# Moving the output projection, gating and key sums of the last pipeline steps to other points and PSUM banks

A Trainium2 kernel in raw Bass, reviewed for correctness before it was run.

## The reference

~~~python
import numpy as np
import jax
import jax.numpy as jnp
def _softmax(x, axis=-1):
    return jax.nn.softmax(x, axis=axis)
def _gelu(x):
    return jax.nn.gelu(x, approximate=True)
def _silu(x):
    return jax.nn.silu(x)
def _sigmoid(x):
    return jax.nn.sigmoid(x)
def _layernorm(x, axis=-1, eps=1e-05):
    m = jnp.mean(x, axis=axis, keepdims=True)
    v = jnp.var(x, axis=axis, keepdims=True)
    return (x - m) / jnp.sqrt(v + eps)
def _scatter_add(tgt, idx, src, axis=0):
    return tgt.at[idx].add(src)
def _segment_sum(src, seg, n):
    return jax.ops.segment_sum(src, seg, n)
kernel_name = 'mk_cond_resid_d1_seqx_r2_f433bc'
def setup_inputs(seed: int=0):
    np.random.seed(seed)
    _w = jnp.asarray
    def _rec_inputs():
        import jax
        import jax.numpy as jnp
        _rk = jax.random.key(seed)
        x = 7.22e-05 + 1 * jax.random.normal(jax.random.fold_in(_rk, 1), (16, 512, 512), jnp.float32)
        _lenS = 512 - jax.random.randint(jax.random.fold_in(_rk, 7), (16,), 0, max(1, 512 // 4) + 1, jnp.int32)
        _lenS2 = 512 - jax.random.randint(jax.random.fold_in(_rk, 8), (16,), 0, max(1, 512 // 4) + 1, jnp.int32)
        cond_1024 = 0.00782532 + 1.00527 * jax.random.normal(jax.random.fold_in(_rk, 11), (16, 512), jnp.float32)
        return (x, cond_1024)
    x, cond_1024 = _rec_inputs()
    def _L0_cond_setup():
        import jax, jax.numpy as jnp
        import numpy as np
        EPS = 1e-06
        HEADS = 16
        def _layernorm(x, weight=None):
            mu = jnp.mean(x, axis=-1, keepdims=True)
            var = jnp.var(x, axis=-1, keepdims=True)
            y = (x - mu) / jnp.sqrt(var + EPS)
            return y if weight is None else y * weight
        def _apply_rope(x, position):
            e = x.shape[-1]
            t = x.shape[-2]
            x_rope, x_pass = (x[..., :e // 2], x[..., e // 2:])
            xr = x_rope.reshape(*x_rope.shape[:-1], -1, 2)
            pos = position[:t].reshape(1, 1, t, -1, 2)
            cos, sin = (pos[..., 0], pos[..., 1])
            x0, x1 = (xr[..., 0], xr[..., 1])
            rot = jnp.stack([x0 * cos - x1 * sin, x1 * cos + x0 * sin], axis=-1)
            rot = rot.reshape(*rot.shape[:-2], -1)
            return jnp.concatenate([rot.astype(x.dtype), x_pass], axis=-1)
        key = jax.random.key(seed)
        ks = jax.random.split(key, 8)
        B, T, D, TD = (8, 512, 512, 512)
        e = D // HEADS
        s = 0.02
        return {'x': jax.random.normal(ks[0], (B, T, D), jnp.float32), 'time': jax.random.normal(ks[1], (B, 1, TD), jnp.float32), 'position': jax.random.normal(ks[2], (T, e // 4, 2), jnp.float32), 'mod_w': jax.random.normal(ks[3], (TD, 3 * D), jnp.float32) * s, 'mod_b': jax.random.normal(ks[4], (3 * D,), jnp.float32) * s, 'w_qkv': jax.random.normal(ks[5], (D, 3 * D), jnp.float32) * s, 'w_out': jax.random.normal(ks[6], (D, D), jnp.float32) * s, 'q_norm_w': jnp.ones((e,), jnp.float32), 'k_norm_w': jnp.ones((e,), jnp.float32)}
    _L0_cond_all = _L0_cond_setup()
    _L0_cond_in = {k: v for k, v in _L0_cond_all.items() if k in ('position', 'mod_w', 'mod_b', 'w_qkv', 'w_out', 'q_norm_w', 'k_norm_w')}
    del _L0_cond_all
    return {'x': x, 'cond_1024': cond_1024, 'L0_cond_position': _L0_cond_in['position'], 'L0_cond_mod_w': _L0_cond_in['mod_w'], 'L0_cond_mod_b': _L0_cond_in['mod_b'], 'L0_cond_w_qkv': _L0_cond_in['w_qkv'], 'L0_cond_w_out': _L0_cond_in['w_out'], 'L0_cond_q_norm_w': _L0_cond_in['q_norm_w'], 'L0_cond_k_norm_w': _L0_cond_in['k_norm_w']}
def reference(x, cond_1024, L0_cond_position, L0_cond_mod_w, L0_cond_mod_b, L0_cond_w_qkv, L0_cond_w_out, L0_cond_q_norm_w, L0_cond_k_norm_w):
    import jax
    import jax.numpy as jnp
    def _L0_cond_ref(x, time, position, mod_w, mod_b, w_qkv, w_out, q_norm_w, k_norm_w):
        import jax, jax.numpy as jnp
        import numpy as np
        EPS = 1e-06
        HEADS = 16
        def _layernorm(x, weight=None):
            mu = jnp.mean(x, axis=-1, keepdims=True)
            var = jnp.var(x, axis=-1, keepdims=True)
            y = (x - mu) / jnp.sqrt(var + EPS)
            return y if weight is None else y * weight
        def _apply_rope(x, position):
            e = x.shape[-1]
            t = x.shape[-2]
            x_rope, x_pass = (x[..., :e // 2], x[..., e // 2:])
            xr = x_rope.reshape(*x_rope.shape[:-1], -1, 2)
            pos = position[:t].reshape(1, 1, t, -1, 2)
            cos, sin = (pos[..., 0], pos[..., 1])
            x0, x1 = (xr[..., 0], xr[..., 1])
            rot = jnp.stack([x0 * cos - x1 * sin, x1 * cos + x0 * sin], axis=-1)
            rot = rot.reshape(*rot.shape[:-2], -1)
            return jnp.concatenate([rot.astype(x.dtype), x_pass], axis=-1)
        B, T, D = x.shape
        H = HEADS
        e = D // H
        h = _layernorm(x)
        mod = jax.nn.silu(time) @ mod_w + mod_b
        shift, scale, gate = jnp.split(mod, 3, axis=-1)
        h = h * (scale + 1.0) + shift
        qkv = (h @ w_qkv).reshape(B, T, 3, H, e).transpose(2, 0, 3, 1, 4)
        q, k, v = (qkv[0], qkv[1], qkv[2])
        q = _apply_rope(_layernorm(q, q_norm_w), position)
        k = _apply_rope(_layernorm(k, k_norm_w), position)
        scores = jnp.einsum('bhqe,bhke->bhqk', q, k) / jnp.sqrt(jnp.asarray(e, q.dtype))
        attn = jax.nn.softmax(scores, axis=-1)
        o = jnp.einsum('bhqk,bhke->bhqe', attn, v)
        o = o.transpose(0, 2, 1, 3).reshape(B, T, D)
        return o @ w_out * gate
    x = x + _L0_cond_ref(x, cond_1024[:, None, :], L0_cond_position, L0_cond_mod_w, L0_cond_mod_b, L0_cond_w_qkv, L0_cond_w_out, L0_cond_q_norm_w, L0_cond_k_norm_w)
    return x
_drawn_inputs = setup_inputs
def setup_inputs(seed=0):
    import zlib
    import numpy as np
    out = dict(_drawn_inputs(seed))
    spreads = {'L0_cond_q_norm_w': (1.0, 0.6), 'L0_cond_k_norm_w': (1.0, 0.6)}
    factors = {'cond_1024': 2.747,
     'L0_cond_position': 4.199,
     'L0_cond_mod_w': 2.69,
     'L0_cond_mod_b': 8.0,
     'L0_cond_w_qkv': 2.695,
     'L0_cond_w_out': 2.688}
    for name, (base, spread) in spreads.items():
        noise = np.random.default_rng([zlib.crc32(name.encode()), seed]).standard_normal(out[name].shape)
        drawn = base * np.exp(spread * noise) if base else spread * noise
        out[name] = jnp.asarray(drawn.astype(out[name].dtype))
    for name, factor in factors.items():
        out[name] = (out[name] * factor).astype(out[name].dtype)
    return out
~~~

## The kernel before

This version passed the check below.

Parts that the change does not touch are left out, as marked.

~~~python
from contextlib import ExitStack
import concourse.bass as bass
from concourse import mybir
ALU = mybir.AluOpType
ACT = mybir.ActivationFunctionType
AX = mybir.AxisListType
F32 = mybir.dt.float32
F32R = mybir.dt.float32r
P = 128
NEWTON = 4
FIRST_TILES = ((0, 1), (1, 4), (4, 6))
FT = 6
def cond_attention_kernel(nc, x, cond, position, mod_w, mod_b, w_qkv, w_out, q_norm_w, k_norm_w, out):
    NB, T, D = x.shape
    E = q_norm_w.shape[0]
    H = D // E
    TT = T // P
    DT = D // P
    HG = P // E
    NG = H // HG
    R = E // 2
    PAIRS = R // 2
    EPS = 1e-6
    SCALE = float(E) ** -0.5
    NT = NB * TT
    NS = NB * NG
    assert TT == 4 and DT == 4 and HG == 4 and NG == 4 and NT == NS
    LAST = NS - 1
    mod_rows = nc.dram_tensor("mod_rows", (NB, 3 * D), F32, kind="Internal").ap()
    x_t = x.rearrange("b (t p) d -> b t p d", p=P)
    out_t = out.rearrange("b (t p) d -> b t p d", p=P)
    def tile(n):
        return 0 <= n < NT
    def group(g):
        return 0 <= g < NS
    def late(s):
        return s > NT - 7
    PROBS_RING = (0, 1, 3, 2)
# ... lines 39 to 42 left out
    with ExitStack() as ctx:
        def sb(name, shape, dt=F32):
            return ctx.enter_context(nc.sbuf_tensor(name, shape, dt))
        def sem(name):
            return ctx.enter_context(nc.semaphore(name))
# ... lines 48 to 86 left out
        SA = ctx.enter_context(nc.psum_tensor("SA", [P, 2, 512], F32))
        SM = ctx.enter_context(nc.psum_tensor("SM", [P, 2, 512], F32))
        MB = ctx.enter_context(nc.psum_tensor("MB", [P, 2, 512], F32))
        O = ctx.enter_context(nc.psum_tensor("O", [P, 512], F32))
        Y = ctx.enter_context(nc.psum_tensor("Y", [P, 512], F32))
# ... lines 92 to 165 left out
        def tile_out(n):
            return oT[:, n % TT, :, :] if (n // TT) % 2 else oT[:, :, n % TT, :]
        def head_rows(i):
            return slice(E * i, E * (i + 1))
        def qm_bank(i):
# ... lines 171 to 175 left out
        def _(sp):
# ... lines 177 to 212 left out
            def load_gate(b):
                if b > 0:
                    sp.wait_ge(y_gated, TT * b)
                sp.dma_start(gate[:], mod_rows[b:b + 1, 2 * D:3 * D].to_broadcast([P, D])).then_inc(ld_gate, 16)
            def load_shift_scale(b):
# ... lines 218 to 258 left out
            for t in range(TT):
                sp.wait_ge(last_added[t], 1)
                sp.dma_start(out_t[NB - 1, t], last_res[t]).then_inc(st_y, 16)
            sp.wait_ge(st_y, 16 * NT)
        @block.tensor
        def _(pe):
            def transpose_x(n):
# ... lines 266 to 271 left out
                for k in range(DT):
                    mm = pe.transpose(SA[:, 1, k * P:(k + 1) * P], x_rows(n)[:, k * P:(k + 1) * P], ident[:])
                mm.then_inc(xT_done, 1)
            def project_part(n, j, bank, first, last):
                x_hi, x_lo = x_buffers(n)
                cols = slice(j * D, (j + 1) * D)
# ... lines 278 to 280 left out
                if last == 3 * DT:
                    mm.then_inc((q_done, k_done, v_done)[j], 1)
            def project(n, j, bank):
                pe.wait_ge(h_hi, n + 1)
                if n < 2:
# ... lines 286 to 291 left out
                project_part(n, j, bank, 2 * DT, 3 * DT)
            def project_out(n, bank, first, last):
                for m in range(first, last):
                    g, (o, w) = m // 3, ((o_hi, wout_hi), (o_hi, wout_lo), (o_lo, wout_hi))[m % 3]
                    mm = pe.matmul(bank, o[:, g, :], w[:, g, :], start=(m == 0), stop=(m == 11))
                if last == 12:
                    mm.then_inc(y_done, 1)
            def project_last(t, first, last):
                bank = last_banks[t]
                for g in range(first, last):
                    for i, (o, w) in enumerate(((last_hi, wout_hi), (last_hi, wout_lo), (last_lo, wout_hi))):
                        mm = pe.matmul(bank, o[g][:, t * P:(t + 1) * P], w[:, g, :],
                                       start=(g == 0 and i == 0), stop=(g == NG - 1 and i == 2))
                if last == NG:
                    mm.then_inc(y_done, 1)
            def transpose_qk(g, j):
                b, i = g // NG, g % NG
                if i == 0:
                    pe.wait_ge(rope_step, 6 * (TT * b + 3) + 3 * (j + 1))
                if g == 0:
                    pe.wait_ge(v_out, TT)
                elif j == 0:
                    pe.wait_ge(max_out, 2 * TT * g)
                for t in range(TT):
                    mm = pe.transpose(MB[:, j, t * P:(t + 1) * P], rows[:, b % 2, t, j, i * P:(i + 1) * P], ident[:])
                mm.then_inc(qkT_done, 1)
            def scores_by_query(g, t):
                n = TT * g + t
# ... lines 320 to 328 left out
                for i in range(HG):
                    r = head_rows(i)
                    mm = pe.matmul(qm_bank(i), qk_hi[r, g % 2, 0, cols], qk_hi[r, g % 2, 1, :], start=True, stop=True)
                mm.then_inc(qm_done, 1)
            def transpose_c(g):
                pe.wait_ge(max_out, 2 * TT * (g + 1))
# ... lines 335 to 338 left out
                for t in range(TT):
                    mm = pe.transpose(SA[:, 0, t * P:(t + 1) * P].bitcast(F32R), cst[:, t, :], ident_r[:])
                mm.then_inc(cT_done, 1)
            def scores_by_key(g, t):
                n = TT * g + t
# ... lines 344 to 348 left out
                if n > 0:
                    pe.wait_ge(s_exp, 2 * n)
                if t == 0 or group(g + 1):
                    pe.wait_ge(max_out, 2 * (n + TT - 1) + 1)
                if t == 2 and tile(g + 6):
                    pe.wait_ge(h_hi, g + 7)
                    pe.wait_ge(h_lo, g + 7)
                cols = slice(t * P, (t + 1) * P)
                ring = g % 2
                for a, c in ((qk_hi, qk_hi), (qk_hi, qk_lo), (qk_lo, qk_hi)):
                    for i in range(HG):
                        r = head_rows(i)
                        pe.matmul(s_bank(i), a[r, ring, 1, cols], c[r, ring, 0, :],
                                  start=(a is qk_hi and c is qk_hi), stop=False)
                for i in range(HG):
                    r = head_rows(i)
                    mm = pe.matmul(s_bank(i), ones_r[r, :], cT[r, :], start=False, stop=True)
                mm.then_inc(s_done, 1)
            def weigh_values(g, t):
                n = TT * g + t
                b = g // NG
                pe.wait_ge(s_exp, 2 * n + 2)
                pe.wait_ge(v_out, TT * b + t + 1)
                if t == 0:
                    if g > 0:
                        pe.wait_ge(o_out, g)
                    else:
                        pe.wait_ge(gate_out, 1)
                for i in range(HG):
                    h = HG * (g % NG) + i
                    mm = pe.matmul(O[head_rows(i), :], vals[:, b % 2, t, E * h:E * (h + 1)],
                                   probs[:, probs_buffer(g, t), i, :],
                                   start=(t == 0), stop=(t == TT - 1), skip_group_check=True)
                mm.then_inc(pv_step, 1)
            def add_over_keys(g):
                if g < LAST - 1:
                    pe.wait_ge(keys_summed, g + 1)
                else:
                    pe.wait_ge(first_added, 16 * (g + 1))
                    pe.wait_ge(second_added, 16 * (g + 1))
                parts = (2,) if g < LAST - 1 else (0, 2)
                for t in parts:
                    for i in range(HG):
                        mm = pe.matmul(Y[head_rows(i), :], ones_r[:, 0:E].bitcast(F32),
                                       probs[:, probs_buffer(g, t), i, :],
                                       start=(t == parts[0]), stop=(t == 2), skip_group_check=True)
                mm.then_inc(ones_done, 1)
            def add_last_sums(t):
                for i in range(HG):
                    mm = pe.matmul(MB[head_rows(i), 0, :], ones_r[:, 0:E].bitcast(F32),
                                   probs[:, probs_buffer(LAST, t), i, :],
                                   start=(t == 0), stop=(t == 3), skip_group_check=True)
                if t == 3:
                    mm.then_inc(ones_done, 1)
            pe.wait_ge(consts, 5)
            pe.wait_ge(silu_ready, 1)
            for c in range(DT):
                mm = pe.transpose(SA[:, 0, c * NB:(c + 1) * NB], silu_sb[:, c * P:(c + 1) * P], ident[0:NB, 0:NB])
            mm.then_inc(siluT_done, 1)
            def modulation_parts(j, bank):
                pe.wait_ge(ld_mod[j], 16)
                for c in range(DT):
                    mm = pe.matmul(bank[head_rows(c), :], siluT[:, c, :], modw_raw[j][:, c, :],
                                   start=True, stop=True, skip_group_check=True)
                mm.then_inc(mod_partial, 1)
            pe.wait_ge(siluT_ready, 1)
            modulation_parts(1, SM[:, 1, :])
            modulation_parts(0, SM[:, 0, :])
            pe.wait_ge(sel_step, 4)
            for j in (1, 0):
                pe.wait_ge(parts_out, 2 - j)
                pe.matmul(MB[:, j, :], sel_first, parts_sb[:, j, :], start=True, stop=True).then_inc(mod_first, 1)
            for j in (1, 0):
                pe.matmul(SM[0:NB, j, :], sel, parts_sb[:, j, :], start=True, stop=True).then_inc(mod_product, 1)
            transpose_x(0)
            project(0, 0, Y[:])
            transpose_x(1)
            project(1, 0, MB[:, 0, :])
            project(0, 2, MB[:, 1, :])
            pe.wait_ge(raw_out, raw_count(0, 0))
            project(0, 1, Y[:])
            transpose_x(2)
            pe.wait_ge(raw_out, raw_count(1, 0))
            project(1, 1, MB[:, 0, :])
            pe.wait_ge(v_out, 1)
            project(2, 0, MB[:, 1, :])
            transpose_x(3)
            pe.wait_ge(raw_out, raw_count(0, 1))
            project(2, 1, Y[:])
            pe.wait_ge(raw_out, raw_count(1, 1))
            project(3, 0, MB[:, 0, :])
            pe.wait_ge(raw_out, raw_count(2, 0))
            project(3, 1, MB[:, 1, :])
            pe.wait_ge(raw_out, raw_count(2, 1))
            project(1, 2, Y[:])
            pe.wait_ge(raw_out, raw_count(3, 0))
            project(2, 2, MB[:, 0, :])
            transpose_x(4)
            pe.wait_ge(raw_out, raw_count(3, 1))
            project(3, 2, MB[:, 1, :])
            modulation_parts(2, O[:])
            pe.wait_ge(v_out, 2)
            project(4, 0, Y[:])
            transpose_x(5)
# ... lines 453 to 464 left out
            project(4, 2, Y[:])
            scores_by_query(0, 2)
            scores_by_query(0, 3)
            pe.wait_ge(ident_ready, 1)
            for s in range(LAST + 1):
                n = s - 5
                transpose_c(s)
                if group(s + 1):
                    transpose_qk(s + 1, 0)
                    transpose_qk(s + 1, 1)
                scores_by_key(s, 0)
                if late(s - 1):
                    weigh_values(s - 1, 3)
                if s > 0 and tile(s + 4):
                    if s > 1:
                        pe.wait_ge(sum_ln, s - 1)
                    if tile(s + 5):
                        pe.wait_ge(raw_out, raw_count(s + 5, 1))
                begun = 5 if s > 0 and not late(s - 1) else 0
                if begun:
                    project_part(s + 4, 2, Y[:], 0, begun)
                if group(s + 1):
                    scores_by_query(s + 1, 0)
                if s > 0 and tile(s + 4):
                    project_part(s + 4, 2, Y[:], begun, 12)
                elif group(s + 1) and n >= 0:
                    pe.wait_ge(o_low, n + 1)
                    pe.wait_ge(sum_ln, s - 1)
                    project_out(n, Y[:], 0, 6)
                if s == LAST:
                    pe.wait_ge(o_low, NT - TT)
                    pe.wait_ge(y_gated, NT - TT - 1)
                    project_out(NT - TT - 1, Y[:], 0, 12)
                scores_by_key(s, 1)
                if late(s):
                    weigh_values(s, 0)
                    if group(s + 1):
                        scores_by_query(s + 1, 1)
                        if tile(s + 4):
                            pe.wait_ge(o_low, n + 1)
                            pe.wait_ge(v_out, s + 5)
                            project_out(n, Y[:], 0, 12)
                        else:
                            project_out(n, Y[:], 6, 12)
                    else:
                        add_last_sums(0)
                        pe.wait_ge(y_gated, NT - TT)
                        add_over_keys(s - 1)
                else:
                    if n >= 0:
                        if n == 0:
                            pe.wait_ge(wout_low, 1)
                        pe.wait_ge(o_low, n + 1)
                        pe.wait_ge(v_out, s + 5)
                        project_out(n, Y[:], 0, 12)
                        transpose_x(s + 6)
                        scores_by_query(s + 1, 1)
                    else:
                        scores_by_query(s + 1, 1)
                        transpose_x(s + 6)
                    weigh_values(s, 0)
                    weigh_values(s, 1)
                    if s > 0:
                        if n >= 0:
                            pe.wait_ge(y_gated, n + 1)
                        else:
                            pe.wait_ge(v_out, s + 5)
                        add_over_keys(s - 1)
                scores_by_key(s, 2)
                if late(s):
                    weigh_values(s, 1)
                    if group(s + 1):
                        scores_by_query(s + 1, 2)
                        pe.wait_ge(y_gated, n + 1)
                        add_over_keys(s - 1)
                    else:
                        add_last_sums(1)
                        pe.wait_ge(last_low, 2)
                        project_last(0, 0, 2)
                else:
                    if s > 0:
                        pe.wait_ge(sum_ln, s)
                    else:
                        pe.wait_ge(v_out, s + 5)
                    pe.wait_ge(h_hi, s + 7)
                    pe.wait_ge(h_lo, s + 7)
                    project_part(s + 6, 0, Y[:], 0, 5)
                    scores_by_query(s + 1, 2)
                    project_part(s + 6, 0, Y[:], 5, 12)
                scores_by_key(s, 3)
                if late(s):
                    weigh_values(s, 2)
                    if group(s + 1):
                        scores_by_query(s + 1, 3)
                        if s == LAST - 1:
                            pe.wait_ge(o_low, NT - TT - 1)
                            pe.wait_ge(sum_ln, s)
                            project_out(NT - TT - 2, Y[:], 0, 12)
                    else:
                        add_last_sums(2)
                        pe.wait_ge(sum_ln, LAST)
                        project_last(1, 0, 2)
                else:
                    pe.wait_ge(raw_out, raw_count(s + 6, 0))
                    project_part(s + 6, 1, Y[:], 0, 8)
                    scores_by_query(s + 1, 3)
                    weigh_values(s, 2)
                    weigh_values(s, 3)
                    project_part(s + 6, 1, Y[:], 8, 12)
            weigh_values(LAST, 3)
            add_last_sums(3)
            pe.wait_ge(last_low, 3)
            project_last(0, 2, 3)
            project_last(1, 2, 3)
            project_last(2, 0, 3)
            project_last(3, 0, 3)
            pe.wait_ge(last_low, NG)
            for t in range(TT):
                project_last(t, 3, 4)
        @block.scalar
        def _(act):
# ... lines 586 to 606 left out
            def guess_roots(n):
                if n >= FT and tile(n):
                    act.wait_ge(x_stats, 2 * (n - FT) + 2)
                act.wait_ge(ss_done, 2 * (n - 1))
                if n > FT:
                    act.wait_ge(x_norm, min(n, NT))
                if n > 2:
                    act.wait_ge(qk_norm, n - 2)
                act.activation(ln_var[:], stats[:, 1:], ACT.Ln, bias=eps[:]).then_inc(root_ln, 1)
                act.wait_ge(root_ln, n - 1)
                act.activation(rstd[:], ln_var[:], ACT.Exp, scale=-0.5).then_inc(root_guess, 1)
            def move_qk(n, j, bank):
                b, t = n // TT, n % TT
                act.wait_ge((q_done, k_done)[j], n + 1)
                if t == 0 and j == 0:
                    if b > 1:
                        act.wait_ge(qkT_done, 2 * NG * (b - 1))
                    elif b == 1:
                        act.wait_ge(mod_partial, 2)
                act.activation(rows[:, b % 2, t, j, :], bank, ACT.Copy).then_inc(raw_out, 1)
            def square(n, j):
                act.wait_ge(raw_out, raw_count(n, j))
                if n > 0 or j > 0:
                    act.wait_ge(ss_done, 2 * n + j)
                act.activation(squares[:], rows[:, (n // TT) % 2, n % TT, j, :], ACT.Square, scale=SCALE
                               ).then_inc(squared, 1)
            def move_v(n, bank):
                b, t = n // TT, n % TT
                act.wait_ge(v_done, n + 1)
                if n == 0:
                    act.wait_ge(parts_out, 2)
                elif n < TT:
                    act.wait_ge(xT_done, 4)
                elif n == TT:
                    act.wait_ge(w_low[2], 1)
                if b > 1:
                    act.wait_ge(pv_step, TT * (NG * (b - 2) + 3) + t + 1)
                act.activation(vals[:, b % 2, t, :], bank, ACT.Copy).then_inc(v_out, 1)
            def move_c(g):
                act.wait_ge(cT_done, g + 1)
# ... lines 647 to 649 left out
            def high_qk(g, j):
                act.wait_ge(qkT_done, 2 * g + j + 1)
                if g == 1:
                    act.wait_ge(v_done, 2)
                elif g > 1:
                    act.wait_ge(s_done, TT * (g - 1))
                if g == 0 and j == 0:
# ... lines 657 to 659 left out
            def move_o(g):
# ... lines 661 to 664 left out
                if b > 0:
                    act.wait_ge(o_low, g - NG + 1)
                act.activation(group_out(g), O[:].rearrange("p (t n) -> p t n", t=TT), ACT.Copy).then_inc(o_out, 1)
            def output_high(n):
                act.wait_ge(o_scaled, NG * (n // TT + 1))
                if n > 0:
                    act.wait_ge(y_done, n)
                act.activation(o_hi[:], tile_out(n), ACT.Copy).then_inc(o_high, 1)
            def log_sums(g, sums):
                act.wait_ge(ones_done, g + 1)
                if g > 0:
                    act.wait_ge(o_scaled, g)
                else:
                    act.wait_ge(parts_out, 3)
                act.activation(sum_inv[:], sums, ACT.Ln).then_inc(sum_ln, 1)
            def inverse_sums(g):
                act.wait_ge(sum_ln, g + 1)
                act.activation(sum_inv[:], sum_inv[:], ACT.Exp, scale=-1.0).then_inc(sum_ready, 1)
            def key_exponentials(g, t, half):
                n = TT * g + t
                if half == 0:
# ... lines 686 to 689 left out
                    elif g > 0 and t == 1:
                        act.wait_ge(pv_step, TT * g)
                        act.wait_ge(second_added, 16 * g)
                    elif g > 0 and g < LAST and t == 2:
                        act.wait_ge(keys_summed, g)
                    elif g > 0:
                        act.wait_ge(ones_done, g)
                    elif t == 0:
                        act.wait_ge(w_low[0], 1)
                    elif t == 1:
                        act.wait_ge(w_low[1], 1)
                    elif t == 2:
                        act.wait_ge(mod_partial, 3)
                    else:
# ... lines 704 to 710 left out
            for j in (1, 0):
                act.wait_ge(mod_first, 2 - j)
                act.activation(shift_scale[:, j, :], MB[:, j, :], ACT.Copy, bias=float(j)).then_inc(mod_out, 1)
            act.wait_ge(w_centred[0], 1)
            weight_high(0)
# ... lines 716 to 728 left out
            square(0, 0)
            move_qk(1, 0, MB[:, 0, :])
            move_v(0, MB[:, 1, :])
            move_qk(0, 1, Y[:])
            square(0, 1)
            x_high(2)
            move_qk(1, 1, MB[:, 0, :])
            guess_roots(2)
            square(1, 0)
            move_qk(2, 0, MB[:, 1, :])
            square(1, 1)
            x_high(3)
# ... lines 741 to 743 left out
            guess_first_roots(2)
            move_qk(3, 0, MB[:, 0, :])
            square(2, 1)
            move_qk(3, 1, MB[:, 1, :])
            guess_roots(4)
            square(3, 0)
            move_v(1, Y[:])
            square(3, 1)
            move_v(2, MB[:, 0, :])
            x_high(4)
            guess_roots(5)
            move_v(3, MB[:, 1, :])
            move_qk(4, 0, Y[:])
            x_high(5)
# ... lines 758 to 762 left out
            act.activation(mod_sb[:, 2, :], O[0:NB, :], ACT.Copy).then_inc(gate_out, 1)
            square(4, 1)
            move_qk(5, 0, Y[:])
            guess_roots(6)
            square(5, 0)
            move_qk(5, 1, SA[:, 0, :])
            move_v(4, Y[:])
            for s in range(LAST + 1):
                if s > 0 and tile(s + 5):
                    move_qk(s + 5, 1, Y[:])
                move_c(s)
                if group(s + 1):
                    high_qk(s + 1, 0)
                    high_qk(s + 1, 1)
                key_exponentials(s, 0, 0)
                key_exponentials(s, 0, 1)
                if s > 0:
                    move_o(s - 1)
                if s == LAST:
                    output_high(NT - TT - 1)
                if tile(s + 5):
                    square(s + 5, 1)
                if s > 0 and tile(s + 4):
                    move_v(s + 4, Y[:])
                key_exponentials(s, 1, 0)
                key_exponentials(s, 1, 1)
                if tile(s + 6):
                    x_high(s + 6)
                if tile(s + 5):
                    guess_roots(s + 7)
                if s > 0 and (s == LAST or not late(s)):
                    log_sums(s - 1, Y[:])
                key_exponentials(s, 2, 0)
                key_exponentials(s, 2, 1)
                if late(s) and s < LAST:
                    log_sums(s - 1, Y[:])
                if s > 0:
                    inverse_sums(s - 1)
                if s == LAST - 1:
                    output_high(s - 4)
                if tile(s + 6):
                    move_qk(s + 6, 0, Y[:])
                key_exponentials(s, 3, 0)
                key_exponentials(s, 3, 1)
                if 0 <= s - 4 and s < LAST - 1:
                    output_high(s - 4)
                if tile(s + 6):
                    square(s + 6, 0)
            log_sums(LAST, MB[:, 0, :])
            inverse_sums(LAST)
        @block.vector
        def _(dve):
            dve.wait_ge(consts, 5)
            dve.tensor_copy(ident_r[:], ident[:]).then_inc(ident_ready, 1)
            dve.memset(eps[:], EPS).then_inc(stats_set, 1)
            dve.memset(stats[:], 1.0).then_inc(stats_set, 1)
            dve.wait_ge(cond_exp, 1)
            dve.tensor_scalar(silu_sb, silu_sb, 1.0, None, ALU.add).then_inc(silu_step, 1)
            dve.wait_ge(silu_step, 1)
            dve.reciprocal(silu_sb, silu_sb).then_inc(silu_step, 1)
            dve.wait_ge(silu_step, 2)
            dve.tensor_tensor(silu_sb, silu_sb, cond_sb, ALU.mult).then_inc(silu_ready, 1)
            for c in range(1, DT):
# ... lines 826 to 832 left out
            dve.tensor_copy(siluT.rearrange("p c (two b) -> p c two b", two=2),
                            SA[:, 0, 0:DT * NB].rearrange("p (c b) -> p c b", c=DT).unsqueeze(2)
                            .to_broadcast([P, DT, 2, NB])).then_inc(siluT_ready, 1)
            def modulation_sum(m, j, bank):
                dve.wait_ge(ld_modb[j], 16)
                dve.wait_ge(mod_partial, m + 1)
                dve.tensor_tensor(parts_sb[:, j, :], bank, bias_rows[j], ALU.add).then_inc(parts_out, 1)
            def first_statistics(m):
                a, b = FIRST_TILES[m]
# ... lines 842 to 876 left out
            def inverse_roots(n):
                done = NEWTON * (n - 2)
                if n >= FT and tile(n):
                    dve.wait_ge(x_stats, 2 * (n - FT) + 2)
                dve.wait_ge(ss_done, 2 * (n - 1))
# ... lines 882 to 932 left out
            def maxima(g, t):
                maximum(g, t, 0)
                maximum(g, t, 1)
            def apply_gate(n, bank, to):
                dve.wait_ge(y_done, n + 1)
                if n % TT == 0:
                    dve.wait_ge(ld_gate, 16 * (n // TT + 1))
                if 0 < n < NT - TT:
                    dve.wait_ge(res_added, n)
                dve.tensor_tensor(to, bank, gate[:], ALU.mult).then_inc(y_gated, 1)
            def last_parts(g):
                dve.wait_ge(o_scaled, NS - NG + g + 1)
                if g == 0:
                    dve.wait_ge(v_done, NT)
                if g == 2:
                    dve.wait_ge(s_done, TT * (NS - 1))
# ... lines 949 to 951 left out
                dve.wait_ge(last_high, g + 1)
                dve.tensor_tensor(lo, o, hi.bitcast(F32), ALU.subtract).then_inc(last_low, 1)
            def weight_mean(j):
                dve.wait_ge(ld_w[j], 16)
# ... lines 956 to 1032 left out
            modulation_sum(2, 2, O[:])
            pass_weights()
            x_low(5)
            square_sums(4, 0)
            x_statistics(6)
            aggregate_x(6)
            low_qk(0, 0)
            low_qk(0, 1)
            square_sums(4, 1)
            maxima(0, 0)
            inverse_roots(6)
            normalize_qk(4)
            maxima(0, 1)
            square_sums(5, 0)
            normalize_x(6)
            maxima(0, 2)
            maxima(0, 3)
            for s in range(LAST + 1):
                if s == LAST:
                    apply_gate(NT - TT - 2, Y[:], gated[:])
                    last_parts(0)
                    last_parts(1)
                if group(s + 1):
                    low_qk(s + 1, 0)
                    low_qk(s + 1, 1)
                if s > 0 and tile(s + 5):
                    square_sums(s + 5, 0)
                if group(s + 1):
                    maxima(s + 1, 0)
                if tile(s + 7):
                    x_statistics(s + 7)
                    aggregate_x(s + 7)
                if tile(s + 5):
                    square_sums(s + 5, 1)
                if s - 5 >= 0 and not late(s):
                    apply_gate(s - 5, Y[:], gated[:])
                if s == LAST:
                    apply_gate(NT - TT - 1, Y[:], gated[:])
                if group(s + 1):
                    maximum(s + 1, 1, 0)
                if tile(s + 6):
                    x_low(s + 6)
                if group(s + 1):
                    maximum(s + 1, 1, 1)
                if late(s) and s < LAST:
                    apply_gate(s - 5, Y[:], gated[:])
                if tile(s + 5):
                    inverse_roots(s + 7)
                    normalize_qk(s + 5)
                if group(s + 1):
                    maxima(s + 1, 2)
                if tile(s + 7):
                    normalize_x(s + 7)
                if group(s + 1):
                    maxima(s + 1, 3)
                if s == LAST:
                    last_parts(2)
            dve.wait_ge(sum_ready, NS)
            dve.wait_ge(pv_step, TT * NS)
            dve.wait_ge(o_low, NT - TT)
            dve.tensor_tensor(group_out(LAST), O[:].rearrange("p (t n) -> p t n", t=TT),
                              sum_inv[:].rearrange("p (t n) -> p t n", t=TT), ALU.mult).then_inc(o_scaled, 1)
            last_parts(NG - 1)
            for t in range(TT):
                apply_gate(NT - TT + t, last_banks[t], last_gated[t])
                if t % 2:
                    dve.wait_ge(ld_last[t], 16)
                    dve.wait_ge(y_gated, NT - TT + t + 1)
                    dve.tensor_tensor(last_res[t], last_res[t], last_gated[t], ALU.add).then_inc(last_added[t], 1)
        @block.gpsimd
        def _(pool):
            pool.memset(ident[:], 0.0).then_inc(consts, 1)
            for rows_of_bias in bias_rows:
                pool.memset(rows_of_bias, 0.0).then_inc(bias_set, 1)
            pool.memset(ones_r[:].bitcast(F32), 1.0).then_inc(consts, 1)
            pool.memset(cst[:].bitcast(F32), 0.0).then_inc(consts, 1)
            pool.wait_ge(consts, 3)
            pool.affine_select(out=ident[:], in_=ident[:], compare_op=ALU.not_equal, fill=1.0, base=0,
                               pattern=[[-1, P]], channel_multiplier=1).then_inc(consts, 2)
            def rotate(n, j):
# ... lines 1113 to 1128 left out
                pool.tensor_tensor(r[:, :, 0:R], r[:, :, 0:R], pair_part[:], ALU.add).then_inc(rope_step, 1)
            def add_residual(n):
                pool.wait_ge(y_gated, n + 1)
                pool.wait_ge(ld_res, 16 * (n + 1))
                pool.tensor_tensor(xres[:], xres[:], gated[:], ALU.add).then_inc(res_added, 1)
            def add_keys(g, t):
                pool.wait_ge(s_exp, 2 * (TT * g + t) + 2)
# ... lines 1136 to 1144 left out
            def scale_o(g):
# ... lines 1146 to 1148 left out
                pool.tensor_tensor(o, o, sum_inv[:].rearrange("p (t n) -> p t n", t=TT), ALU.mult
                                   ).then_inc(o_scaled, 1)
            def output_low(n):
                pool.wait_ge(o_high, n + 1)
                pool.tensor_tensor(o_lo[:], tile_out(n), o_hi[:].bitcast(F32), ALU.subtract).then_inc(o_low, 1)
            pool.wait_ge(tables_ready, 1)
            for n in range(5):
                if n == 4:
                    pool.wait_ge(wout_high, 1)
                    pool.tensor_tensor(wout_lo[:], wout_raw, wout_hi[:].bitcast(F32), ALU.subtract
                                       ).then_inc(wout_low, 1)
                rotate(n, 0)
                rotate(n, 1)
            for s in range(LAST + 1):
                if s == LAST:
                    add_residual(NT - TT - 2)
                    output_low(NT - TT - 1)
                    scale_o(s - 1)
                    add_residual(NT - TT - 1)
                    break
                if s > 0:
                    sum_keys(s - 1)
                add_keys(s, 1)
                if s - 5 >= 0 and not late(s):
                    add_residual(s - 5)
                if tile(s + 5):
                    rotate(s + 5, 0)
                if s > 0:
                    scale_o(s - 1)
                if tile(s + 5):
                    rotate(s + 5, 1)
                if late(s):
                    add_residual(s - 5)
                if s == LAST - 1:
                    output_low(s - 4)
                add_keys(s, 3)
                if 0 <= s - 4 and s < LAST - 1:
                    output_low(s - 4)
            for t in (0, 2):
                pool.wait_ge(ld_last[t], 16)
                pool.wait_ge(y_gated, NT - TT + t + 1)
                pool.tensor_tensor(last_res[t], last_res[t], last_gated[t], ALU.add).then_inc(last_added[t], 1)
_INS = ["x", "cond_1024", "L0_cond_position", "L0_cond_mod_w", "L0_cond_mod_b", "L0_cond_w_qkv",
        "L0_cond_w_out", "L0_cond_q_norm_w", "L0_cond_k_norm_w"]
def kernel(**inputs):
    import numpy as _np
    import concourse.bacc as _bacc
    from concourse import mybir as _mybir
    from concourse.bass_utils import run_bass_kernel_spmd as _run
    nc = _bacc.Bacc("TRN2", target_bir_lowering=False, num_devices=1)
    arrays, args = {}, []
    for name in _INS:
        a = _np.ascontiguousarray(inputs[name])
        arrays[f"in_{name}_dram"] = a
        args.append(nc.dram_tensor(f"in_{name}_dram", a.shape, _mybir.dt.from_np(a.dtype),
                                   kind="ExternalInput").ap())
    shape = tuple(inputs["x"].shape)
    args.append(nc.dram_tensor("out_0_dram", shape, _mybir.dt.float32, kind="ExternalOutput").ap())
# ... lines 1207 to 1210 left out
~~~

## The change

In the last steps of the pipeline, where no further tiles are projected, the change gives bank `Y` a new order. Each late step before the last two adds its key sums first and projects an output tile at its end, and the gate and residual for that tile move to the start of the next step. The split of the high and low parts of the output (`output_high`, `output_low`) moves later to match. The second-to-last group's key sums go to `MB[:, 1, :]`, so that `Y` stays free for the last ordinary output tile and the tail waits less.

~~~diff
--- before.py
+++ after.py
@@ -379,18 +379,18 @@
                     mm = pe.matmul(O[head_rows(i), :], vals[:, b % 2, t, E * h:E * (h + 1)],
                                    probs[:, probs_buffer(g, t), i, :],
                                    start=(t == 0), stop=(t == TT - 1), skip_group_check=True)
                 mm.then_inc(pv_step, 1)
-            def add_over_keys(g):
+            def add_over_keys(g, bank):
                 if g < LAST - 1:
                     pe.wait_ge(keys_summed, g + 1)
                 else:
                     pe.wait_ge(first_added, 16 * (g + 1))
                     pe.wait_ge(second_added, 16 * (g + 1))
                 parts = (2,) if g < LAST - 1 else (0, 2)
                 for t in parts:
                     for i in range(HG):
-                        mm = pe.matmul(Y[head_rows(i), :], ones_r[:, 0:E].bitcast(F32),
+                        mm = pe.matmul(bank[head_rows(i), :], ones_r[:, 0:E].bitcast(F32),
                                        probs[:, probs_buffer(g, t), i, :],
                                        start=(t == parts[0]), stop=(t == 2), skip_group_check=True)
                 mm.then_inc(ones_done, 1)
             def add_last_sums(t):
@@ -479,38 +479,29 @@
                     if s > 1:
                         pe.wait_ge(sum_ln, s - 1)
                     if tile(s + 5):
                         pe.wait_ge(raw_out, raw_count(s + 5, 1))
+                    else:
+                        pe.wait_ge(y_gated, n)
                 begun = 5 if s > 0 and not late(s - 1) else 0
                 if begun:
                     project_part(s + 4, 2, Y[:], 0, begun)
                 if group(s + 1):
                     scores_by_query(s + 1, 0)
                 if s > 0 and tile(s + 4):
                     project_part(s + 4, 2, Y[:], begun, 12)
-                elif group(s + 1) and n >= 0:
-                    pe.wait_ge(o_low, n + 1)
-                    pe.wait_ge(sum_ln, s - 1)
-                    project_out(n, Y[:], 0, 6)
-                if s == LAST:
-                    pe.wait_ge(o_low, NT - TT)
-                    pe.wait_ge(y_gated, NT - TT - 1)
-                    project_out(NT - TT - 1, Y[:], 0, 12)
                 scores_by_key(s, 1)
                 if late(s):
                     weigh_values(s, 0)
                     if group(s + 1):
                         scores_by_query(s + 1, 1)
-                        if tile(s + 4):
-                            pe.wait_ge(o_low, n + 1)
-                            pe.wait_ge(v_out, s + 5)
-                            project_out(n, Y[:], 0, 12)
-                        else:
-                            project_out(n, Y[:], 6, 12)
                     else:
                         add_last_sums(0)
-                        pe.wait_ge(y_gated, NT - TT)
-                        add_over_keys(s - 1)
+                        add_over_keys(s - 1, MB[:, 1, :])
+                    if s == LAST - 1:
+                        pe.wait_ge(o_low, n + 1)
+                        pe.wait_ge(y_gated, n)
+                        project_out(n, Y[:], 0, 12)
                 else:
                     if n >= 0:
                         if n == 0:
                             pe.wait_ge(wout_low, 1)
@@ -528,20 +519,24 @@
                         if n >= 0:
                             pe.wait_ge(y_gated, n + 1)
                         else:
                             pe.wait_ge(v_out, s + 5)
-                        add_over_keys(s - 1)
+                        add_over_keys(s - 1, Y[:])
                 scores_by_key(s, 2)
                 if late(s):
-                    weigh_values(s, 1)
                     if group(s + 1):
+                        weigh_values(s, 1)
                         scores_by_query(s + 1, 2)
-                        pe.wait_ge(y_gated, n + 1)
-                        add_over_keys(s - 1)
+                        if tile(s + 4):
+                            pe.wait_ge(v_out, s + 5)
+                        pe.wait_ge(y_gated, n + 1 if s == LAST - 1 else n)
+                        add_over_keys(s - 1, Y[:])
                     else:
+                        pe.wait_ge(o_low, NT - TT)
+                        pe.wait_ge(y_gated, NT - TT - 1)
+                        project_out(NT - TT - 1, Y[:], 0, 12)
+                        weigh_values(s, 1)
                         add_last_sums(1)
-                        pe.wait_ge(last_low, 2)
-                        project_last(0, 0, 2)
                 else:
                     if s > 0:
                         pe.wait_ge(sum_ln, s)
                     else:
@@ -555,15 +550,18 @@
                 if late(s):
                     weigh_values(s, 2)
                     if group(s + 1):
                         scores_by_query(s + 1, 3)
-                        if s == LAST - 1:
-                            pe.wait_ge(o_low, NT - TT - 1)
-                            pe.wait_ge(sum_ln, s)
-                            project_out(NT - TT - 2, Y[:], 0, 12)
+                        m = n + 1 if s == LAST - 1 else n
+                        pe.wait_ge(o_low, m + 1)
+                        pe.wait_ge(sum_ln, s)
+                        project_out(m, Y[:], 0, 12)
                     else:
                         add_last_sums(2)
                         pe.wait_ge(sum_ln, LAST)
+                        pe.wait_ge(last_low, 2)
+                        project_last(0, 0, 2)
+                        pe.wait_ge(y_gated, NT - TT)
                         project_last(1, 0, 2)
                 else:
                     pe.wait_ge(raw_out, raw_count(s + 6, 0))
                     project_part(s + 6, 1, Y[:], 0, 8)
@@ -777,22 +775,24 @@
                 key_exponentials(s, 0, 0)
                 key_exponentials(s, 0, 1)
                 if s > 0:
                     move_o(s - 1)
-                if s == LAST:
-                    output_high(NT - TT - 1)
+                if s >= LAST - 1:
+                    output_high(s - 5 if s < LAST else NT - TT - 1)
                 if tile(s + 5):
                     square(s + 5, 1)
                 if s > 0 and tile(s + 4):
                     move_v(s + 4, Y[:])
                 key_exponentials(s, 1, 0)
                 key_exponentials(s, 1, 1)
+                if late(s - 1) and s < LAST - 1:
+                    output_high(s - 5)
                 if tile(s + 6):
                     x_high(s + 6)
                 if tile(s + 5):
                     guess_roots(s + 7)
                 if s > 0 and (s == LAST or not late(s)):
-                    log_sums(s - 1, Y[:])
+                    log_sums(s - 1, Y[:] if s < LAST else MB[:, 1, :])
                 key_exponentials(s, 2, 0)
                 key_exponentials(s, 2, 1)
                 if late(s) and s < LAST:
                     log_sums(s - 1, Y[:])
@@ -803,9 +803,9 @@
                 if tile(s + 6):
                     move_qk(s + 6, 0, Y[:])
                 key_exponentials(s, 3, 0)
                 key_exponentials(s, 3, 1)
-                if 0 <= s - 4 and s < LAST - 1:
+                if 0 <= s - 4 and not late(s):
                     output_high(s - 4)
                 if tile(s + 6):
                     square(s + 6, 0)
             log_sums(LAST, MB[:, 0, :])
@@ -1047,10 +1047,11 @@
             normalize_x(6)
             maxima(0, 2)
             maxima(0, 3)
             for s in range(LAST + 1):
+                if late(s - 1):
+                    apply_gate(s - 6 if s < LAST else NT - TT - 2, Y[:], gated[:])
                 if s == LAST:
-                    apply_gate(NT - TT - 2, Y[:], gated[:])
                     last_parts(0)
                     last_parts(1)
                 if group(s + 1):
                     low_qk(s + 1, 0)
@@ -1073,9 +1074,9 @@
                 if tile(s + 6):
                     x_low(s + 6)
                 if group(s + 1):
                     maximum(s + 1, 1, 1)
-                if late(s) and s < LAST:
+                if s == LAST - 1:
                     apply_gate(s - 5, Y[:], gated[:])
                 if tile(s + 5):
                     inverse_roots(s + 7)
                     normalize_qk(s + 5)
@@ -1165,25 +1166,29 @@
                     output_low(NT - TT - 1)
                     scale_o(s - 1)
                     add_residual(NT - TT - 1)
                     break
+                if late(s - 1):
+                    add_residual(s - 6)
+                if s == LAST - 1:
+                    output_low(s - 5)
                 if s > 0:
                     sum_keys(s - 1)
                 add_keys(s, 1)
-                if s - 5 >= 0 and not late(s):
+                if late(s - 1) and s < LAST - 1:
+                    output_low(s - 5)
+                if s - 5 >= 0 and not late(s) or s == LAST - 1:
                     add_residual(s - 5)
                 if tile(s + 5):
                     rotate(s + 5, 0)
                 if s > 0:
                     scale_o(s - 1)
                 if tile(s + 5):
                     rotate(s + 5, 1)
-                if late(s):
-                    add_residual(s - 5)
                 if s == LAST - 1:
                     output_low(s - 4)
                 add_keys(s, 3)
-                if 0 <= s - 4 and s < LAST - 1:
+                if 0 <= s - 4 and not late(s):
                     output_low(s - 4)
             for t in (0, 2):
                 pool.wait_ge(ld_last[t], 16)
                 pool.wait_ge(y_gated, NT - TT + t + 1)
~~~

## The check

The check is the build for the chip, then a run in the instruction-level simulator with its race detector on. The run must end, and the outputs must be finite and agree with the reference within bounds. The ways it can end:

A. it passes
B. a data race: two accesses to the same memory (SBUF, PSUM or DRAM) that nothing orders, a PSUM bank conflict among them
C. a semaphore race: a wait that different increments can meet, or an increment or clear that is not ordered with a wait and can change what the wait sees
D. deadlock or hang: instructions wait on each other for ever, whether the build finds the cycle, the simulator stops, or the run times out
E. NaN or inf turns up in an output or on the way
F. wrong values: finite, but they differ from the reference by more than the check allows
G. a read of memory that was never written or still holds another tile's data, or an access out of bounds
H. the build refuses the kernel: no space, an operand or instruction that the hardware rules do not allow, or a check of the builder such as low-precision accumulation
I. the chip stops the program with an error

## The review, before the run

Sizes: NT = NS = 64, LAST = 63, TT = NG = 4. `late(s)` holds for s >= 58, `tile(s + 5)` for s <= 58 and `tile(s + 4)` for s <= 59.

**Bank Y, PE order.**
- s = 58: `project_part(62, 2)`, then `add_over_keys(57, Y)` after `v_out` >= 63, then `project_out(53)` after `sum_ln` >= 58.
- s = 59: the new `pe.wait_ge(y_gated, n)` is 54, so `apply_gate(53)` has read Y before `project_part(63, 2)`.
- s = 60 and 61: `y_gated` >= 55 and 56 come before the key sums. `sum_ln` >= 60 and 61 come before `project_out(55)` and `project_out(56)`.
- s = 62: tile 57 after `y_gated` >= 57, sums after 58, tile 58 after `sum_ln` >= 62.
- s = 63: tile 59 after `y_gated` >= 59.

Each overwrite has a wait for the last reader. Tiles 53 to 59 are each projected once, in order.

**Bank MB[:, 1].** `add_over_keys(62, MB[:, 1, :])` follows `transpose_c(63)`, which waits for `max_out` >= 512, so every maximum has been read. `log_sums` reads the same bank. `project_last(0, 0, 2)` now follows `sum_ln` >= 63, and `project_last(1, 0, 2)` follows `y_gated` >= 60. That fits `last_banks` beginning with MB[:, 1] and Y, though its definition is not shown.

**DVE and Pool gate order.** `apply_gate` runs 52 at s = 57, 53 to 55 at s = 59 to 61, 56 and 57 at s = 62, and 58 and 59 at s = 63. `add_residual` follows the same order. `gated` is protected by `res_added`. Counts agree.

**o_hi and o_lo.** `output_high(n)` waits for `y_done` >= n, so the previous projection has finished with the pair. After the change, `output_high(53)` is at s = 57 and there is none at s = 58. Tiles 54, 55 and 56 are at s = 59, 60 and 61, after `key_exponentials(s, 1, 1)`. Tiles 57 and 58 are at s = 62, and 59 is at s = 63. The order is right, but its position against `move_o` needs working out.

**oT, the least trusted place.** `tile_out` alternates between `oT[:, t, :, :]` and `oT[:, :, t, :]`, so group g overwrites the slice that held tile g - 4 of the batch before. `move_o` guards this with `act.wait_ge(o_low, g - NG + 1)`.

At s = 59 ACT runs `move_o(58)` after `key_exponentials(59, 0, 1)`. It waits for `o_low` >= 55, which means that `output_low(54)` is done. That instruction waits for `o_high` >= 55, which means `output_high(54)`.

The old code ran `output_high(s - 4)` at the end of s = 58. The new condition `0 <= s - 4 and not late(s)` drops it there. The new `if late(s - 1) and s < LAST - 1: output_high(s - 5)` issues it at s = 59, behind `move_o(58)` in the same in-order ACT stream. `o_low` stands at 54, and only an ACT instruction behind the wait can lead to 55.

Pool closes a second cycle. At s = 59 it reaches `add_keys(59, 1)` before `output_low(54)`. That waits for `s_exp` >= 2 * 237 + 2 = 476, while ACT has produced 474. PE stops at `weigh_values(59, 0)`, which needs `o_out` >= 59 from `move_o(58)`.

No other line shown increments `o_low`, so nothing outside breaks the cycle. The omitted lines of `move_o` come before this wait and presumably define `b = g // NG` = 14, so the wait applies. The same conflict returns at s = 60, 61 and 62; `output_high(57)` follows `move_o(61)`, which needs `o_low` >= 58. At s = 63 the order is sound, because `move_o(62)` needs only tile 58. This is the unsatisfiable set of waits that the Trainium skill's "Debugging Trainium Hangs" lists first among kernel-level causes.

**Earlier failure.** Step 58 shows no unordered access. Dtypes, shapes and matmul flags are unchanged apart from the bank argument. Numerics are untouched.

Chances: A 3%, B 2%, C 1%, D 91%, E 0.5%, F 1%, G 0.5%, H 0.5%, I 0.5%.

Forecast: D

## The result

The version deadlocked.

~~~text
DeadlockException: Deadlock detected!
simulate(): machine quiescent with 28 timeline(s) still parked — deadlock:
  core 0 I-13254: parked on DeviceAcquire { device: Engine { engine: PE, component: WAIT_STAGE }, role: OTHER, parts: DeviceParts { mask: 65535, mode: 0 } }
  core 0 I-13254: parked on SemWait { wait: SyncWait { sync_type: semaphore, id: 150, ant_name: Some("o_out"), wait_mode: sem_ge_imm, wait_value: Some(59), wait_reg: None }, receive_overhead_ns: 29 }
  core 0 I-13255: parked on DeviceAcquire { device: Engine { engine: PE, component: WAIT_STAGE }, role: OTHER, parts: DeviceParts { mask: 65535, mode: 0 } }
  core 0 I-13256: parked on DeviceAcquire { device: Engine { engine: PE, component: WAIT_STAGE }, role: OTHER, parts: DeviceParts { mask: 65535, mode: 0 } }
  core 0 I-13257: parked on DeviceAcquire { device: Engine { engine: PE, component: WAIT_STAGE }, role: OTHER, parts: DeviceParts { mask: 65535, mode: 0 } }
  core 0 I-13259: parked on DeviceAcquire { device: Engine { engine: PE, component: WAIT_STAGE }, role: OTHER, parts: DeviceParts { mask: 65535, mode: 0 } }
  core 0 I-17766: parked on SemWait { wait: SyncWait { sync_type: semaphore, id: 185, ant_name: Some("o_low"), wait_mode: sem_ge_imm, wait_value: Some(55), wait_reg: None }, receive_overhead_ns: 8 }
  core 0 I-17768: parked on DeviceAcquire { device: Engine { engine: Activation, component: WAIT_STAGE }, role: OTHER, parts: DeviceParts { mask: 65535, mode: 0 } }
  core 0 I-21523: parked on SemWait { wait: SyncWait { sync_type: semaphore, id: 137, ant_name: Some("qm_done"), wait_mode: sem_ge_imm, wait_value: Some(242), wait_reg: None }, receive_overhead_ns: 7 }
  core 0 I-21525: parked on DeviceAcquire { device: Engine { engine: DVE, component: WAIT_STAGE }, role: OTHER, parts: DeviceParts { mask: 65535, mode: 0 } }
  core 0 I-21527: parked on DeviceAcquire { device: Engine { engine: DVE, component: WAIT_STAGE }, role: OTHER, parts: DeviceParts { mask: 65535, mode: 0 } }
  core 0 I-21529: parked on DeviceAcquire { device: Engine { engine: DVE, component: WAIT_STAGE }, role: OTHER, parts: DeviceParts { mask: 65535, mode: 0 } }
  core 0 I-21531: parked on DeviceAcquire { device: Engine { engine: DVE, component: WAIT_STAGE }, role: OTHER, parts: DeviceParts { mask: 65535, mode: 0 } }
  core 0 I-21533: parked on DeviceAcquire { device: Engine { engine: DVE, component: WAIT_STAGE }, role: OTHER, parts: DeviceParts { mask: 65535, mode: 0 } }
  core 0 I-21535: parked on DeviceAcquire { device: Engine { engine: DVE, component: WAIT_STAGE }, role: OTHER, parts: DeviceParts { mask: 65535, mode: 0 } }
[cut]
~~~

## The repair

A later version passed the same check. Against the failing version:

~~~diff
--- before.py
+++ after.py
@@ -767,31 +767,31 @@
             move_v(4, Y[:])
             for s in range(LAST + 1):
                 if s > 0 and tile(s + 5):
                     move_qk(s + 5, 1, Y[:])
                 move_c(s)
                 if group(s + 1):
                     high_qk(s + 1, 0)
                     high_qk(s + 1, 1)
                 key_exponentials(s, 0, 0)
+                if late(s - 1) and s < LAST:
+                    output_high(s - 5)
                 key_exponentials(s, 0, 1)
                 if s > 0:
                     move_o(s - 1)
-                if s >= LAST - 1:
-                    output_high(s - 5 if s < LAST else NT - TT - 1)
+                if s == LAST:
+                    output_high(NT - TT - 1)
                 if tile(s + 5):
                     square(s + 5, 1)
                 if s > 0 and tile(s + 4):
                     move_v(s + 4, Y[:])
                 key_exponentials(s, 1, 0)
                 key_exponentials(s, 1, 1)
-                if late(s - 1) and s < LAST - 1:
-                    output_high(s - 5)
                 if tile(s + 6):
                     x_high(s + 6)
                 if tile(s + 5):
                     guess_roots(s + 7)
                 if s > 0 and (s == LAST or not late(s)):
                     log_sums(s - 1, Y[:] if s < LAST else MB[:, 1, :])
                 key_exponentials(s, 2, 0)
                 key_exponentials(s, 2, 1)
                 if late(s) and s < LAST:
@@ -1163,25 +1163,22 @@
             for s in range(LAST + 1):
                 if s == LAST:
                     add_residual(NT - TT - 2)
                     output_low(NT - TT - 1)
                     scale_o(s - 1)
                     add_residual(NT - TT - 1)
                     break
                 if late(s - 1):
                     add_residual(s - 6)
-                if s == LAST - 1:
                     output_low(s - 5)
                 if s > 0:
                     sum_keys(s - 1)
                 add_keys(s, 1)
-                if late(s - 1) and s < LAST - 1:
-                    output_low(s - 5)
                 if s - 5 >= 0 and not late(s) or s == LAST - 1:
                     add_residual(s - 5)
                 if tile(s + 5):
                     rotate(s + 5, 0)
                 if s > 0:
                     scale_o(s - 1)
                 if tile(s + 5):
                     rotate(s + 5, 1)
                 if s == LAST - 1:
~~~

## Which parts matter

Each of these was run through the same check:

- the repair without its part at lines 779 to 780 (from `if s >= LAST - 1:`) of the failing version: failed with a data race ("RaceCondition: Single-core race (core 0) / READ(oT) without proper synchronization with prior op WRITE(oT) which is Activation instruction #1459, but this READ is only synchronized with Activation instructions through #1457. / Prior Instruction I-17886 : ACT Activation wait:S[o_low]>=58 out=[dt.float32@oT_set+128:[[2048, 128], [512, 4], [1, 128]]] in=[dt.float32@O_set:[[512, 128], [1, 512]], 0, 1, 0] func=ActivationFunctionType.Copy  update:S[o_out]++1")
- the repair without its part at lines 787 to 788 (from `if late(s - 1) and s < LAST - 1:`) of the failing version: failed with a data race ("RaceCondition: Single-core race (core 0) / READ(oT) without proper synchronization with prior op WRITE(oT) which is Activation instruction #1413, but this READ is only synchronized with Activation instructions through #1412. / Prior Instruction I-17769 : ACT Activation wait:S[o_low]>=55 out=[dt.float32@oT_set+1024:[[2048, 128], [1, 512]]] in=[dt.float32@O_set:[[512, 128], [1, 512]], 0, 1, 0] func=ActivationFunctionType.Copy  update:S[o_out]++1")
- the repair without its part at lines 1177 to 1178 (from `if late(s - 1) and s < LAST - 1:`) of the failing version: failed with a data race ("RaceCondition: Single-core race (core 0) / READ(o_lo) without proper synchronization with prior op WRITE(o_lo) which is Pool instruction #743, but this READ is only synchronized with Pool instructions through #741. / Prior Instruction I-23547 :  PL TensorTensor wait:S[o_high]>=55 out=[dt.float32r@o_lo_set:[[512, 128], [1, 512]]] in=[dt.float32@oT_set+1024:[[2048, 128], [1, 512]], dt.float32@o_hi_set:[[512, 128], [1, 512]]] op=AluOpType.subtract  update:S[o_low]++1")
- only the part of the repair at lines 776 to 776 (from `key_exponentials(s, 0, 1)`) of the failing version: deadlocked, as before
- only the part of the repair at lines 779 to 780 (from `if s >= LAST - 1:`) of the failing version: deadlocked, as before
- only the part of the repair at lines 787 to 788 (from `if late(s - 1) and s < LAST - 1:`) of the failing version: deadlocked, as before

## Why

**Fault.** The change moves `output_high` for tiles 54 to 57, and `output_low` for tiles 54 to 56, behind instructions that must wait for them. The bytes at stake are in `oT`. `move_o(g)` overwrites the slice that held tile g - 4, and the kept line `act.wait_ge(o_low, g - NG + 1)` makes it wait until that tile has been split.

The earlier version ran `output_high(54)` and `output_low(54)` at the end of trip s = 58, under `s < LAST - 1`. The new condition `not late(s)` drops them there, because `late(58)` is true. Tile 53, split at s = 57, leaves `o_low` at 54.

**First cycle, ACT alone.** The code order at s = 59 is:
1. `key_exponentials(59, 0, 1)`
2. `move_o(58)`, waiting for `o_low` >= 58 - 4 + 1 = 55
3. `key_exponentials(59, 1, ...)`
4. `output_high(54)`, from `if late(s - 1) and s < LAST - 1:`

Only `output_low(54)` raises `o_low` to 55. It waits for `o_high` >= 55, which step 4 gives. The waiter stands in front of its own holder.

**Second cycle, ACT and Pool.** Pool at s = 59 has `add_keys(59, 1)` in front of `output_low(54)`. `add_keys(59, 1)` waits for `s_exp` >= 2 * 237 + 2 = 476. ACT stands at 474 and gives the rest only after `move_o(58)`.

**The message.** I-17766 waits for `o_low` 55: this is `move_o(58)`. I-13254 on PE waits for `o_out` 59: this is `weigh_values(59, 0)`, which needs `move_o(58)`. DVE's `qm_done` 242 matches `scores_by_query(60, 1)`, 4 * 60 + 1 + 1 = 242, which PE holds behind `weigh_values(59, 0)`. DVE only follows. Pool's own entry is not in the printed part of the message.

**Repair.** It leaves every wait in place and cures the order.
- `output_high(s - 5)` runs for s = 59 to 62 before `move_o(s - 1)`. Alone this still deadlocked, which fits the second cycle.
- On Pool, removing `if s == LAST - 1:` puts `output_low(s - 5)` under `late(s - 1)`, before `sum_keys` and `add_keys`. This breaks the second cycle. It was not run alone, nor was the repair run without it.
- The other three parts remove or narrow the old call sites. Leaving one in gives a second copy and a race:
  - With lines 787 to 788 kept, `output_high(54)` runs again after the `move_o` that waits for `o_low` 55, and the tool reports a read of `oT`.
  - With 779 to 780 kept, `output_high(57)` runs again after the `move_o` that waits for 58.
  - With 1177 to 1178 kept, `output_low` writes `o_lo` twice. The first copy can already satisfy the reader's count.
- Changing either of the two old ACT sites alone still deadlocked.

**Not involved.** The new order of bank `Y`, the `MB[:, 1, :]` key sums, the added `y_gated` waits and the new gate order all stay in the version that passed.

**Not settled.** Trips 60 to 62 were never reached. By code order the ACT cycle returns in each of them. The Pool cycle returns only at 60 and 61, since `output_low(57)` already stood before `add_keys(62, 1)`. Whether `output_high` must sit between the two halves of `key_exponentials` is not shown; by code order, any place in the same trip before `move_o(s - 1)` would break the first cycle (not run).

## On a chip

It would hang a chip as well: ACT would wait for an `o_low` count that only work behind that wait can lead to, and the run would end in a timeout. This rests on the code order, on the strict in-order queues that the Trainium skill's "PSUM — Partial Sum Buffer" gives for ScalarE and GpSimd, and on its "Debugging Trainium Hangs", which names an unsatisfiable set of semaphore waits as a cause of hangs.

## The review in hindsight

The review was right in letter, place and numbers. The deciding step was to treat the moved `output_high` as a producer for `move_o`, and to compare their places in the ACT stream at s = 59: "`o_low` stands at 54, and only an ACT instruction behind the wait can lead to 55." The tool's `o_low` 55 and PE's `o_out` 59 match the waits it named.

It also found the second cycle through `add_keys(59, 1)`, with 476 against 474. The run with only the early `output_high` added still deadlocked, as that cycle predicts.

Its one "presumably" was that `b` is `g // NG` in the omitted lines, so the wait applies; the parked wait confirms that it applies. Its claim that group g overwrites the slice of tile g - 4 is confirmed for g = 58 by the race texts. `move_o` with wait 55 writes `oT_set+1024`, and `output_low` with wait `o_high` 55 reads the same place. No real flaw shows.

## What to carry to other kernels

When a step is moved later in an in-order stream, find every wait that its result feeds, directly or through another engine, and check trip by trip that none of those waits now stands before it. Do this separately on each engine in the chain: here correcting ACT alone still deadlocked, which fits the Pool link being out of order too. When a step is moved, also remove its old call site, because each duplicate left in place here became a data race.
